# A change to a kernel

A Trainium2 kernel in raw Bass. Each change is traced through the code before it is run; then its result is given, and at the end why.

## The inputs

From the reference program:

~~~python
kernel_name = 'mk_lm_tower_d1_tok_ids256_r4_e57e85'
~~~

The reference program's inputs, by name, type and shape:

~~~text
x: int32 [32, 128]
fside_BS_continuous_positions: float32 [32, 128]
L0_tok_emb: float32 [64, 64]
L0_tok_locality_shapes: float32 [64, 4]
L0_tok_w1: float32 [128, 64, 7]
L0_tok_b1: float32 [128]
L0_tok_w2: float32 [64, 128, 5]
L0_tok_b2: float32 [64]
L0_tok_w3: float32 [1, 64, 3]
L0_tok_b3: float32 [1]
L0_tok_multiscale_widths: float32 [4]
L0_tok_scale_weights: float32 [4]
L0_attn_Wq: float32 [64, 512]
L0_attn_bq: float32 [512]
L0_attn_Wk: float32 [64, 512]
L0_attn_bk: float32 [512]
L0_attn_Wv: float32 [64, 512]
L0_attn_bv: float32 [512]
L0_attn_Wo: float32 [512, 64]
L0_attn_bo: float32 [64]
L0_ffn_Wq_pk: float32 [64, 512]
L0_ffn_pk_keys: float32 [2, 64, 8, 32]
L0_ffn_Wq: float32 [64, 512]
L0_ffn_keys_table: float32 [32768, 64]
L0_ffn_values_table: float32 [32768, 64]
L0_ffn_Wo: float32 [512, 64]
~~~

## The kernel

This version passes the check below. Parts that the changes do not touch are left out, as marked.

~~~python
import math
from contextlib import ExitStack
import numpy as np
import concourse.bass as bass
from concourse import mybir
F32 = mybir.dt.float32
I32 = mybir.dt.int32
U32 = mybir.dt.uint32
ALU = mybir.AluOpType
ACT = mybir.ActivationFunctionType
AX_X = mybir.AxisListType.X
B, S, D = 32, 128, 64
# ... lines 13 to 15 left out
NSC = 4
H = 8
LAT = 512
NK, DK = 64, 32
TOP = 16
# ... lines 21 to 26 stand in the diff
PHI_INT = 1618.0
TTT_SCALE = PHI_INT / 8.0
SIN_C = PHI * math.sqrt(2.0) * 51.85
COS_C = math.pi / PHI
ROUND = 12582912.0
TWO_PI = 6.283185
# ... lines 33 to 37 left out
LAST_RUNS = PAIRS_OF.index(1)
CONSTS = {}
_at = 0
for _name, _width in (("ident", 128), ("causal", S), ("candno", NCAND), ("headof", H), ("vocab", 1),
                      ("bytepos", 1), ("lneps", 1), ("halfpi", 1)):
# ... lines 43 to 49 stand in the diff
    p = np.arange(128)
    def put(name, value):
        a, b = CONSTS[name]
        c[:, a:b] = value
    put("ident", np.eye(128, dtype=np.float32))
# ... lines 55 to 63 left out
def build(nc, d):
    ctx = ExitStack()
    with ctx:
        def sb(name, shape, dt=F32):
            return ctx.enter_context(nc.sbuf_tensor(name, shape, dt))
        def sem(name):
            return ctx.enter_context(nc.semaphore(name))
# ... lines 71 to 78 left out
        neg_b3 = sb("neg_b3", [128, 1])
# ... lines 80 to 83 left out
        wq = sb("wq", [D + 1, LAT])
        wk = sb("wk", [D + 1, LAT])
        wv = sb("wv", [D + 1, LAT])
        wo = sb("wo", [128, 4, D])
        bo = sb("bo", [1, D])
        f_wq = sb("f_wq", [D, LAT])
        f_wpk = sb("f_wpk", [D, LAT])
        pkbd = sb("pkbd", [128, 4, 4 * NK])
        f_wo = sb("f_wo", [128, 4, D])
        ones = sb("ones", [1, 128])
        def const(name, parts=128):
            a, b = CONSTS[name]
            return cst[0:parts, a:b]
        ident = const("ident")
# ... lines 98 to 101 left out
        conv2 = sb("conv2", [C2, S + K3 - 1])
        looked = sb("looked", [128, D + 4])
        col = sb("col", [128, 24])
        (CENTER, ABSW, PHASE, ECTX, EAMP, CTX, AMP, SUM, MEAN, VAR, SD, RS, NEWT) = [
            col[:, i:i + 1] for i in range(13)]
# ... lines 107 to 120 left out
        h2 = sb("h2", [128, D])
        xc = sb("xc", [128, D])
        sq = sb("sq", [128, D])
        xn = sb("xn", [128, 128])
        xt = sb("xt", [D + 1, S])
        xt2 = sb("xt2", [D, S])
        qt = sb("qt", [128, 4, S])
        kt = sb("kt", [128, 4, S])
        vt = sb("vt", [128, LAT])
        big_a = sb("big_a", [128, H, S])
        big_b = sb("big_b", [128, H, S])
        big_c = sb("big_c", [128, H, S])
        big_d = sb("big_d", [128, H, S])
        big_i = sb("big_i", [128, H, S], I32)
        hstat = sb("hstat", [128, 4, H])
        attn_t = sb("attn_t", [128, H, S])
        ctx_t = sb("ctx_t", [128, 4, S])
# ... lines 138 to 146 left out
        picks = sb("picks", [128, H, TOP, NCAND])
        row_no = sb("row_no", [128, H, TOP])
        weight = sb("weight", [128, H, TOP])
        rows_t = sb("rows_t", [128, S], U32)
# ... lines 151 to 162 stand in the diff
        ps_s = ctx.enter_context(nc.psum_tensor("scores", [128, H, S], F32))
        ps_t = ctx.enter_context(nc.psum_tensor("turned", [128, H, S], F32))
        ps_kv = ctx.enter_context(nc.psum_tensor("kvsum", [128, S, H], F32))
        ps_conv1 = ps_a[:, 0:S]
        ps_conv2 = ps_a[0:C2, S:2 * S]
        ps_conv3 = ps_a[:, 2 * S:2 * S + 1]
        ps_look = ps_b[:, 0:D + 4]
# ... lines 170 to 214 stand in the diff
        dve_step, act_step, pool_step = sem("dve_step"), sem("act_step"), sem("pool_step")
        class Steps:
            def __init__(self, eng, own):
                self.eng, self.own, self.n = eng, own, 0
            def finish(self):
                self.settle()
                self.eng.sem_clear(self.own)
                self.n = 0
            def step(self, ins):
                ins.then_inc(self.own, 1)
                self.n += 1
            def settle(self):
                self.eng.wait_ge(self.own, self.n)
            def link(self, ins):
                self.step(ins)
                self.settle()
        weight_loads = [
# ... lines 232 to 241 left out
            (wo[:, :, :], d["wo"].rearrange("(c p) n -> p c n", p=128)), (bo[:, :], d["bo"][:, :]),
            (f_wq[:, :], d["f_wq"][:, :]), (f_wpk[:, :], d["f_wpk"][:, :]),
            (f_wo[:, :, :], d["f_wo"].rearrange("(c p) n -> p c n", p=128)),
        ]
        key_loads = [(pkbd[DK * (h % 4):DK * (h % 4 + 1), 2 * p + h // 4, NK * (h % 4):NK * (h % 4 + 1)],
# ... lines 247 to 313 stand in the diff
                act.wait_ge(turn_set, b + 1)
# ... lines 315 to 366 stand in the diff
            step, settle, link = own.step, own.settle, own.link
            V = nc.vector
            def over_keys(x):
                return x.unsqueeze(2).to_broadcast([128, H, S])
            def normalise(src, n, b):
                link(V.tensor_reduce(SUM, src, AX_X, ALU.add))
                link(V.tensor_scalar(MEAN, SUM, 1.0 / D, None, ALU.mult))
                link(V.tensor_scalar(xc[:, :], src, MEAN, None, ALU.subtract))
# ... lines 375 to 386 stand in the diff
                settle()
                for u in groups:
                    step(V.max_index(numbers[:, u, 0:8], out[:, u, 0:8], values[:, u, :]))
                    step(V.match_replace(spare[:, u, :], out[:, u, 0:8], values[:, u, :], LOWEST))
                settle()
                for u in groups:
                    step(V.max(out[:, u, 8:16], spare[:, u, :]))
                settle()
# ... lines 395 to 404 stand in the diff
                step(V.tensor_scalar(CENTER, looked[:, D:D + 1], 0.05, const("bytepos"), ALU.mult, ALU.add))
                link(V.scalar_tensor_tensor(ABSW, looked[:, D + 1:D + 2], -1.0, looked[:, D + 1:D + 2],
                                            ALU.mult, ALU.max))
                step(V.tensor_scalar(width[:, :], scale_width[:, :], ABSW, 1e-5, ALU.mult, ALU.add))
                step(V.tensor_scalar(PHASE, looked[:, D + 3:D + 4], 0.5, 0.25, ALU.mult, ALU.add))
                settle()
                step(V.reciprocal(rwidth[:, :], width[:, :]))
                dve.wait_ge(pos_in, 16 * (b + 1))
# ... lines 413 to 417 left out
                V.tensor_scalar(z[:, :, :], turn[:, :, :], -16.0, None, ALU.max).then_inc(z_set, 1)
                dve.wait_ge(z_set, b + 1)
                link(V.tensor_scalar(turn[:, :, :], z[:, :, :], PHASE, None, ALU.add))
                link(V.tensor_scalar(whole[:, :, :], turn[:, :, :], ROUND, -ROUND, ALU.add, ALU.add))
                V.tensor_tensor(turn[:, :, :], turn[:, :, :], whole[:, :, :], ALU.subtract).then_inc(turn_set, 1)
                dve.wait_ge(gate_exp, b + 1)
# ... lines 424 to 427 left out
                dve.wait_ge(gauss_done, b + 1)
                dve.wait_ge(wave_done, b + 1)
                link(V.tensor_tensor(wave[:, :, :], wave[:, :, :], gauss[:, :, :], ALU.mult))
                link(V.tensor_scalar(basis[:, :], wave[:, 0, :], coef[:, 0:1], None, ALU.mult))
                for s in range(1, NSC):
                    ins = V.scalar_tensor_tensor(basis[:, :], wave[:, s, :], coef[:, s:s + 1], basis[:, :],
                                                 ALU.mult, ALU.add)
                    if s < NSC - 1:
                        link(ins)
                ins.then_inc(amps_set, 1)
                dve.wait_ge(field_done, b + 1)
                link(V.tensor_copy(h1[:, :], ps_field))
# ... lines 440 to 445 stand in the diff
                link(V.tensor_copy(big_i[:, :, :], big_a[:, :, :]))
                link(V.tensor_tensor(big_b[:, :, :], big_i[:, :, :], big_a[:, :, :], ALU.is_gt))
                link(V.tensor_tensor(big_c[:, :, :], big_i[:, :, :], big_b[:, :, :], ALU.subtract))
                link(V.tensor_scalar(big_i[:, :, :], big_c[:, :, :], 1.0 / 3.0, 0.25, ALU.mult, ALU.add))
# ... lines 450 to 457 stand in the diff
                dve.wait_ge(exp_done, b + 1)
                link(V.tensor_reduce(hstat[:, 1, :], big_a[:, :, :], AX_X, ALU.add))
                link(V.reciprocal(hstat[:, 2, :], hstat[:, 1, :]))
                V.tensor_tensor(big_a[:, :, :], big_a[:, :, :], over_keys(hstat[:, 2, :]),
# ... lines 462 to 486 stand in the diff
                for src, dst in ((top, cand), (top_nof, cand_row)):
                    at = 0
                    for a in range(LAST_RUNS):
                        n = PAIRS_OF[a]
                        step(V.tensor_tensor(dst[:, :, at:at + n], src[:, H:2 * H, 0:n],
                                             src[:, 0:H, a:a + 1].to_broadcast([128, H, n]), ALU.add))
                        at += n
                    n = TOP - LAST_RUNS
                    step(V.tensor_tensor(dst[:, :, at:at + n], src[:, 0:H, LAST_RUNS:TOP],
                                         src[:, H:2 * H, 0:1].to_broadcast([128, H, n]), ALU.add))
                settle()
# ... lines 498 to 503 stand in the diff
                                     .to_broadcast([128, H * TOP, NCAND]),
                                     const("candno").unsqueeze(1).to_broadcast([128, H * TOP, NCAND]),
                                     ALU.is_equal))
                link(V.tensor_tensor(picks[:, :, :, :], picks[:, :, :, :],
                                     cand_row[:, :, :].unsqueeze(2).to_broadcast([128, H, TOP, NCAND]), ALU.mult))
                step(V.tensor_reduce(row_no[:, :, :].rearrange("p h r -> p (h r)"), flat, AX_X, ALU.add))
                dve.wait_ge(best_exp, b + 1)
                link(V.tensor_reduce(hstat[:, 0, :], weight[:, :, :], AX_X, ALU.add))
                link(V.reciprocal(hstat[:, 1, :], hstat[:, 0, :]))
                V.tensor_tensor(weight[:, :, :], weight[:, :, :],
                                hstat[:, 1, :].unsqueeze(2).to_broadcast([128, H, TOP]),
                                ALU.mult).then_inc(picks_set, 1)
                dve.wait_ge(picks_turned, b + 1)
                if not (isinstance(b, int) and b == 0):
# ... lines 518 to 577 stand in the diff
                ins.then_inc(conv1_sum, 1)
                mm(ps_look, onehot[:, K1 // 2:K1 // 2 + S], vocab_rows[:, :], start=True,
                   stop=True).then_inc(lookup_done, 1)
                pe.wait_ge(conv1_act, b + 1)
                for k in range(K2):
                    ins = mm(ps_conv2, w2[:, k, :], conv1[:, k:k + S], start=(k == 0), stop=(k == K2 - 1))
                ins.then_inc(conv2_sum, 1)
                pe.wait_ge(conv2_act, b + 1)
# ... lines 586 to 677 stand in the diff
    a = {k: np.asarray(v) for k, v in inputs.items()}
    consts, row_base = shape_constants()
    layout = {
        "ids": a["x"].reshape(-1),
# ... lines 682 to 712 left out
~~~

## The check

Each version is built for the chip and then run in the instruction-level simulator with its race detector on. The run must end, and the outputs must be finite and agree with the reference within bounds. A version can fail by a data race, a semaphore race, a deadlock, NaN or inf, wrong values, a read of memory that it has not written, or a refusal by the build. The simulator fills memory that was never written with NaN and refuses most reads of bytes that still belong to an earlier tile. The race detector takes semaphore waits and drains, with what follows from them, as order. Queue order serves between TensorE's matmuls and transposes, except in the row-tile case below; on another engine it does not order a compute instruction's write after an earlier compute instruction's read, whatever the distance. It also counts as data races, when nothing orders them, two engines on one PSUM bank and 32-partition quadrant, reads included; two matmuls from different row tiles of one tiling mode into one bank and quadrant; and two Pool instructions in which different Q7 cores both read or both write the same 16 partitions, the cores being counted from each operand's start partition. A wait on an engine's compute instruction covers its earlier compute instructions. Most reads of SBUF or PSUM bytes last written under another tensor's name are refused, padding included.

## Change 1, to the kernel above

~~~diff
--- before.py
+++ after.py
@@ -21,6 +21,7 @@
 ROWS = NK * NK
 GT = 16
 NG = S // GT
+LATE = (6, 7)
 KVW = 2 * D
 PHI = (1.0 + math.sqrt(5.0)) / 2.0
 PHI_INV = float(np.float32(1.0 / PHI))
@@ -43,7 +44,7 @@
     CONSTS[_name] = (_at, _at + _width)
     _at += _width
 NCONST = _at
-def slot(h):
+def score_slot(h):
     return 4 * (h % 2) + h // 2
 def shape_constants():
     c = np.zeros((128, NCONST), np.float32)
@@ -151,12 +152,19 @@
         weight_t = sb("weight_t", [128, S])
         rows_live = sb("rows_live", [128, S], U32)
         wmask = sb("wmask", [128, S, H])
-        xt2_live = sb("xt2_live", [D, S])
-        h2_live = sb("h2_live", [128, D])
+        xt2_1 = sb("xt2_1", [D, S])
+        h2_1 = sb("h2_1", [128, D])
+        xt2_2 = sb("xt2_2", [D, S])
+        h2_2 = sb("h2_2", [128, D])
         gat = sb("gat", [128, S, KVW])
         kvt = sb("kvt", [128, H, S])
         f_qt = sb("f_qt", [D, H, S])
         f_v = sb("f_v", [128, H, D])
+        f_a = sb("f_a", [128, H, S])
+        f_b = sb("f_b", [128, H, S])
+        f_stat = sb("f_stat", [128, 4, H])
+        f_t = sb("f_t", [128, H, S])
+        f_ctx = sb("f_ctx", [128, 4, S])
         out_sb = sb("out_sb", [128, D])
         ps = [ctx.enter_context(nc.psum_tensor(f"bank{i}", [128, 512], F32)) for i in range(2)]
         ps_a, ps_b = ps
@@ -170,45 +178,47 @@
         ps_field = ps_b[:, 128:128 + D]
         ps_xt = ps_b[:, 256:256 + S]
         ps_out = ps_b[:, 384:384 + D]
-        ps_no = ps_b[:, 0:128]
-        ps_w = ps_b[:, 128:256]
+        ps_no = ps_t[:, 0, :]
+        ps_w = ps_t[:, 1, :]
         ps_q = ps_s[:, 0:4, :]
         ps_k = ps_s[:, 4:8, :]
         ps_v = ps_t[:, 0:4, :].rearrange("p a b -> p (a b)")
         ps_ctx = ps_a[:, :].rearrange("p (c q) -> p c q", c=4)
         loaded = sem("loaded")
         ready = sem("ready")
-        ids_in, pos_in, stored = sem("ids_in"), sem("pos_in"), sem("stored")
+        ids_in, pos_in = sem("ids_in"), sem("pos_in")
+        stored = sem("stored")
         onehot_set, conv1_sum, lookup_done, conv1_act = (
             sem("onehot_set"), sem("conv1_sum"), sem("lookup_done"), sem("conv1_act"))
         conv2_sum, conv2_act, conv3_sum, gate_exp = (
             sem("conv2_sum"), sem("conv2_act"), sem("conv3_sum"), sem("gate_exp"))
-        looked_up = sem("looked_up")
-        z_set, turn_set, gauss_done, wave_done = sem("z_set"), sem("turn_set"), sem("gauss_done"), sem("wave_done")
+        looked_up, z_set, turn_set, gauss_done, wave_done = (
+            sem("looked_up"), sem("z_set"), sem("turn_set"), sem("gauss_done"), sem("wave_done"))
         amps_set, field_done = sem("amps_set"), sem("field_done")
+        var_set, sd_done = sem("var_set"), sem("sd_done")
         xn_set, xt_done, xt_copied = sem("xn_set"), sem("xt_done"), sem("xt_copied")
-        var_set, sd_done = sem("var_set"), sem("sd_done")
         qkv_done, q_copied, k_copied, v_copied = (
             sem("qkv_done"), sem("q_copied"), sem("k_copied"), sem("v_copied"))
-        scores_done, abs_done, shifted, exp_done = (
-            sem("scores_done"), sem("abs_done"), sem("shifted"), sem("exp_done"))
-        prob_set, damp_turn, damp_exp, damp_cos, damp_sin = (
-            sem("prob_set"), sem("damp_turn"), sem("damp_exp"), sem("damp_cos"), sem("damp_sin"))
-        damped, turned_done, turned_copied = sem("damped"), sem("turned_done"), sem("turned_copied")
+        scores_done, abs_done, scores_used, shifted, exp_done = (
+            sem("scores_done"), sem("abs_done"), sem("scores_used"), sem("shifted"), sem("exp_done"))
+        prob_set, damp_turn, damp_exp, damp_cos, damp_sin, damped = (
+            sem("prob_set"), sem("damp_turn"), sem("damp_exp"), sem("damp_cos"), sem("damp_sin"), sem("damped"))
+        turned_done, turned_copied = sem("turned_done"), sem("turned_copied")
         ctx_done, ctx_copied, out_done = sem("ctx_done"), sem("ctx_copied"), sem("out_done")
         pkq_done, pkq_copied, sim_done = sem("pkq_done"), sem("pkq_copied"), sem("sim_done")
         best_shifted, best_exp, picks_set, picks_turned = (
             sem("best_shifted"), sem("best_exp"), sem("picks_set"), sem("picks_turned"))
         rows_ready = sem("rows_ready")
         rows_taken = sem("rows_taken")
-        handed = sem("handed")
         landed = [sem(f"landed{g}") for g in range(NG)]
+        wmask_set = sem("wmask_set")
         group_used = [sem(f"group_used{g}") for g in range(NG)]
+        kept = sem("kept")
         kv_copied = sem("kv_copied")
         fq_done, fq_copied, fv_done, fv_copied = (
             sem("fq_done"), sem("fq_copied"), sem("fv_done"), sem("fv_copied"))
-        fsim_done, fshifted, fexp_done, fprob_set = (
-            sem("fsim_done"), sem("fshifted"), sem("fexp_done"), sem("fprob_set"))
+        fsim_done, fsim_used, fshifted, fexp_done, fprob_set = (
+            sem("fsim_done"), sem("fsim_used"), sem("fshifted"), sem("fexp_done"), sem("fprob_set"))
         fturned_done, fturned_copied, fctx_done, fctx_copied, fout_done, out_set = (
             sem("fturned_done"), sem("fturned_copied"), sem("fctx_done"), sem("fctx_copied"),
             sem("fout_done"), sem("out_set"))
@@ -247,67 +257,77 @@
                       d["pk"][p, h]) for p in range(2) for h in range(H)]
         N_LOADS = 16 * (len(weight_loads) + len(key_loads))
         block = ctx.enter_context(nc.Block())
+        def stages(b):
+            return {"search": b < B, "field": b < B - 1, "combine": 1 <= b <= B, "rear": 2 <= b <= B + 1}
+        FULL = {"search": True, "field": True, "combine": True, "rear": True}
+        LOOP = (2, B - 1)
+        def run_slots(eng, slot):
+            for b in range(LOOP[0]):
+                slot(b, **stages(b))
+            with eng.Fori(*LOOP) as b:
+                slot(b, **FULL)
+            for b in range(LOOP[1], B + 2):
+                slot(b, **stages(b))
         @block.sync
         def _(sp):
             def load(b):
                 sp.dma_start(ids[:, :], d["ids"][bass.ds(b * S, S)].partition_broadcast(VOCAB)).then_inc(ids_in, 16)
                 sp.dma_start(pos[:, :], d["pos"][bass.ds(b * S, S)].partition_broadcast(128)).then_inc(pos_in, 16)
-            def load_next(b):
-                sp.wait_ge(onehot_set, b)
-                sp.wait_ge(z_set, b)
-                load(b)
-            def store(b):
-                sp.wait_ge(out_set, b + 1)
-                sp.dma_start(d["out"][bass.ds(b * S, S), :], out_sb[:, :]).then_inc(stored, 16)
+            def slot(b, search, field, combine, rear):
+                if field:
+                    sp.wait_ge(onehot_set, b + 1)
+                    sp.wait_ge(z_set, b + 1)
+                    load(b + 1)
+                if rear:
+                    sp.wait_ge(out_set, b - 1)
+                    sp.dma_start(d["out"][bass.ds((b - 2) * S, S), :], out_sb[:, :]).then_inc(stored, 16)
             load(0)
             for dst, src in weight_loads:
                 sp.dma_start(dst, src).then_inc(loaded, 16)
             sp.wait_ge(ready, 1)
             for dst, src in key_loads:
                 sp.dma_start(dst, src).then_inc(loaded, 16)
-            with sp.Fori(1, B) as b:
-                load_next(b)
-                store(b - 1)
-            store(B - 1)
-            sp.wait_ge(stored, 16 * B)
+            run_slots(sp, slot)
+            sp.wait_ge(stored, 16 * (B + 1))
         @block.gpsimd
         def _(pool):
             own = Steps(pool, pool_step)
-            def gather(b):
+            def gather(b, first=False):
                 pool.wait_ge(rows_ready, b + 1)
-                if not (isinstance(b, int) and b == 0):
+                if not first:
                     for g in range(NG):
                         pool.wait_ge(landed[g], 16 * GT * b)
-                own.step(pool.tensor_tensor(rows_live[:, :], rows_t[:, :],
+                own.link(pool.tensor_tensor(rows_live[:, :], rows_t[:, :],
                                             row_base[:, :].to_broadcast([128, S]), ALU.add))
-                own.settle()
                 pool.sem_inc(rows_taken, 1)
                 for g in range(NG):
                     own.settle()
-                    if not (isinstance(b, int) and b == 0):
+                    if not first:
                         pool.wait_ge(group_used[g], b)
                     for t in range(g * GT, (g + 1) * GT):
                         pool.indirect_dma_start(
                             gat[:, t, :], None, d["table"][:, :],
                             bass.IndirectOffsetOnAxis(rows_live[:, t:t + 1], 0)).then_inc(landed[g], 16)
                 own.finish()
+            pool.sem_inc(stored, 16)
             pool.wait_ge(loaded, N_LOADS)
-            gather(0)
+            gather(0, first=True)
             with pool.Fori(1, B) as b:
                 gather(b)
         @block.scalar
         def _(act):
             own = Steps(act, act_step)
             A = nc.scalar.activation
-            def front(b):
+            def convolve(b):
                 act.wait_ge(conv1_sum, b + 1)
                 A(conv1[:, K2 // 2:K2 // 2 + S], ps_conv1, ACT.Gelu, bias=b1[:, 0:1]).then_inc(conv1_act, 1)
                 act.wait_ge(conv2_sum, b + 1)
                 A(conv2[:, K3 // 2:K3 // 2 + S], ps_conv2, ACT.Gelu, bias=b2[:, 0:1]).then_inc(conv2_act, 1)
+            def field_rest(b):
+                act.wait_ge(conv3_sum, b + 1)
+                own.step(A(ECTX, ps_conv3, ACT.Exp, scale=-1.0, bias=neg_b3[:, 0:1]))
                 act.wait_ge(looked_up, b + 1)
-                own.step(A(EAMP, looked[:, D + 2:D + 3], ACT.Exp, scale=-1.0))
-                act.wait_ge(conv3_sum, b + 1)
-                A(ECTX, ps_conv3, ACT.Exp, scale=-1.0, bias=neg_b3[:, 0:1]).then_inc(gate_exp, 1)
+                A(EAMP, looked[:, D + 2:D + 3], ACT.Exp, scale=-1.0).then_inc(gate_exp, 1)
                 act.wait_ge(z_set, b + 1)
                 own.link(A(gauss[:, :, :], z[:, :, :], ACT.Square))
                 A(gauss[:, :, :], gauss[:, :, :], ACT.Exp, scale=-0.5).then_inc(gauss_done, 1)
@@ -315,52 +335,66 @@
                 A(wave[:, :, :], turn[:, :, :], ACT.Sin, scale=TWO_PI).then_inc(wave_done, 1)
                 act.wait_ge(var_set, 2 * b + 1)
                 A(SD, VAR, ACT.Sqrt, scale=1.0 / D, bias=const("lneps")).then_inc(sd_done, 1)
-                act.wait_ge(qkv_done, b + 1)
-                A(qt[:, :, :], ps_q, ACT.Copy).then_inc(q_copied, 1)
-                A(vt[:, :], ps_v, ACT.Copy).then_inc(v_copied, 1)
-                act.wait_ge(scores_done, b + 1)
-                A(big_a[:, :, :], ps_s[:, :, :], ACT.Abs, scale=TTT_SCALE).then_inc(abs_done, 1)
-                act.wait_ge(shifted, b + 1)
-                A(big_a[:, :, :], big_d[:, :, :], ACT.Exp).then_inc(exp_done, 1)
-                act.wait_ge(prob_set, b + 1)
-                own.link(A(big_c[:, :, :], big_a[:, :, :], ACT.Square))
-                A(big_c[:, :, :], big_c[:, :, :], ACT.Exp, scale=-1.0 / PHI).then_inc(damp_exp, 1)
-                A(big_d[:, :, :], big_a[:, :, :], ACT.Sin, scale=-COS_C, bias=const("halfpi")).then_inc(damp_cos, 1)
-                act.wait_ge(damp_turn, b + 1)
-                A(big_b[:, :, :], big_b[:, :, :], ACT.Sin, scale=TWO_PI).then_inc(damp_sin, 1)
-                act.wait_ge(turned_done, b + 1)
-                A(attn_t[:, :, :], ps_t[:, :, :], ACT.Copy).then_inc(turned_copied, 1)
-                act.wait_ge(ctx_done, b + 1)
-                A(ctx_t[:, :, :], ps_ctx, ACT.Copy).then_inc(ctx_copied, 1)
-                act.wait_ge(var_set, 2 * b + 2)
-                A(SD, VAR, ACT.Sqrt, scale=1.0 / D, bias=const("lneps")).then_inc(sd_done, 1)
-                act.wait_ge(pkq_done, b + 1)
-                A(ctx_t[:, :, :], ps_ctx, ACT.Copy).then_inc(pkq_copied, 1)
-                act.wait_ge(best_shifted, b + 1)
-                A(weight[:, :, :], weight[:, :, :], ACT.Exp).then_inc(best_exp, 1)
-                own.finish()
-            def rear(b):
+            def keep_sums(r, n):
                 half = S // 2
-                for n in range(2):
-                    act.wait_ge(group_used[(n + 1) * NG // 2 - 1], b + 1)
-                    A(kvt[:, :, n * half:(n + 1) * half],
-                      ps_kv[:, n * half:(n + 1) * half, :].rearrange("p t h -> p h t"),
-                      ACT.Copy).then_inc(kv_copied, 1)
-                act.wait_ge(fv_done, b + 1)
-                A(f_v[:, :, :], ps_t[:, :, D:KVW], ACT.Copy).then_inc(fv_copied, 1)
-                act.wait_ge(fshifted, b + 1)
-                A(big_b[:, :, :], big_a[:, :, :], ACT.Exp).then_inc(fexp_done, 1)
-                act.wait_ge(fturned_done, b + 1)
-                A(attn_t[:, :, :], ps_t[:, :, :], ACT.Copy).then_inc(fturned_copied, 1)
-                act.wait_ge(fctx_done, b + 1)
-                A(ctx_t[:, :, :], ps_ctx, ACT.Copy).then_inc(fctx_copied, 1)
+                act.wait_ge(group_used[(n + 1) * NG // 2 - 1], r + 1)
+                A(kvt[:, :, n * half:(n + 1) * half],
+                  ps_kv[:, n * half:(n + 1) * half, :].rearrange("p t h -> p h t"),
+                  ACT.Copy).then_inc(kv_copied, 1)
+            def slot(b, search, field, combine, rear):
+                r = b - 2
+                if search:
+                    act.wait_ge(qkv_done, b + 1)
+                    A(qt[:, :, :], ps_q, ACT.Copy).then_inc(q_copied, 1)
+                    A(vt[:, :], ps_v, ACT.Copy).then_inc(v_copied, 1)
+                    act.wait_ge(scores_done, b + 1)
+                    A(big_a[:, :, :], ps_s[:, :, :], ACT.Abs, scale=TTT_SCALE).then_inc(abs_done, 1)
+                if rear:
+                    keep_sums(r, 0)
+                if search:
+                    act.wait_ge(shifted, b + 1)
+                    A(big_a[:, :, :], big_d[:, :, :], ACT.Exp).then_inc(exp_done, 1)
+                    act.wait_ge(prob_set, b + 1)
+                    own.link(A(big_c[:, :, :], big_a[:, :, :], ACT.Square))
+                    A(big_c[:, :, :], big_c[:, :, :], ACT.Exp, scale=-1.0 / PHI).then_inc(damp_exp, 1)
+                    act.wait_ge(damp_turn, b + 1)
+                    A(big_b[:, :, :], big_b[:, :, :], ACT.Sin, scale=TWO_PI).then_inc(damp_sin, 1)
+                    A(big_d[:, :, :], big_a[:, :, :], ACT.Sin, scale=-COS_C, bias=const("halfpi")).then_inc(damp_cos, 1)
+                if rear:
+                    keep_sums(r, 1)
+                    act.wait_ge(fv_done, r + 1)
+                    A(f_v[:, :, :], ps_t[:, :, D:KVW], ACT.Copy).then_inc(fv_copied, 1)
+                if search:
+                    act.wait_ge(turned_done, b + 1)
+                    A(attn_t[:, :, :], ps_t[:, :, :], ACT.Copy).then_inc(turned_copied, 1)
+                    act.wait_ge(ctx_done, b + 1)
+                    A(ctx_t[:, :, :], ps_ctx, ACT.Copy).then_inc(ctx_copied, 1)
+                    act.wait_ge(var_set, 2 * b + 2)
+                    A(SD, VAR, ACT.Sqrt, scale=1.0 / D, bias=const("lneps")).then_inc(sd_done, 1)
+                    act.wait_ge(pkq_done, b + 1)
+                    A(ctx_t[:, :, :], ps_ctx, ACT.Copy).then_inc(pkq_copied, 1)
+                if rear:
+                    act.wait_ge(fshifted, r + 1)
+                    A(f_b[:, :, :], f_a[:, :, :], ACT.Exp).then_inc(fexp_done, 1)
+                    act.wait_ge(fturned_done, r + 1)
+                    A(f_t[:, :, :], ps_t[:, :, :], ACT.Copy).then_inc(fturned_copied, 1)
+                    act.wait_ge(fctx_done, r + 1)
+                    A(f_ctx[:, :, :], ps_ctx, ACT.Copy).then_inc(fctx_copied, 1)
+                if field:
+                    convolve(b + 1)
+                if search:
+                    act.wait_ge(best_shifted, b + 1)
+                    A(weight[:, :, :], weight[:, :, :], ACT.Exp).then_inc(best_exp, 1)
+                if field:
+                    field_rest(b + 1)
+                if own.n:
+                    own.finish()
             act.wait_ge(loaded, N_LOADS)
             act.wait_ge(ready, 2)
-            front(0)
-            with act.Fori(1, B) as b:
-                front(b)
-                rear(b - 1)
-            rear(B - 1)
+            convolve(0)
+            field_rest(0)
+            own.finish()
+            run_slots(act, slot)
         @block.vector
         def _(dve):
             own = Steps(dve, dve_step)
@@ -375,12 +409,11 @@
                 link(V.tensor_tensor(sq[:, :], xc[:, :], xc[:, :], ALU.mult))
                 V.tensor_reduce(VAR, sq[:, :], AX_X, ALU.add).then_inc(var_set, 1)
                 dve.wait_ge(sd_done, 2 * b + n + 1)
-                link(V.reciprocal(RS, SD))
+                step(V.reciprocal(RS, SD))
                 link(V.tensor_scalar(VAR, VAR, 1.0 / D, LN_EPS, ALU.mult, ALU.add))
                 link(V.tensor_scalar(NEWT, RS, RS, VAR, ALU.mult, ALU.mult))
                 link(V.tensor_scalar(NEWT, NEWT, -0.5, 1.5, ALU.mult, ALU.add))
-                link(V.tensor_tensor(RS, RS, NEWT, ALU.mult))
-                V.tensor_scalar(xn[:, 0:D], xc[:, :], RS, None, ALU.mult).then_inc(xn_set, 1)
+                V.tensor_scalar(xn[:, 0:D], xc[:, :], RS, NEWT, ALU.mult, ALU.mult).then_inc(xn_set, 1)
             def best16(groups, values, spare, out, numbers):
                 for u in groups:
                     step(V.max(out[:, u, 0:8], values[:, u, :]))
@@ -395,10 +428,11 @@
                 for u in groups:
                     step(V.max_index(numbers[:, u, 8:16], out[:, u, 8:16], spare[:, u, :]))
                 settle()
-            def front(b):
+            def one_hot(b):
                 dve.wait_ge(ids_in, 16 * (b + 1))
                 V.tensor_scalar(onehot[:, K1 // 2:K1 // 2 + S], ids[:, :], const("vocab", VOCAB), None,
                                 ALU.is_equal).then_inc(onehot_set, 1)
+            def field(b):
                 dve.wait_ge(lookup_done, b + 1)
                 V.tensor_copy(looked[:, :], ps_look).then_inc(looked_up, 1)
                 dve.wait_ge(looked_up, b + 1)
@@ -440,6 +474,7 @@
                 normalise(h1[:, :], 0, b)
                 dve.wait_ge(xt_done, 2 * b + 1)
                 V.tensor_copy(xt[0:D, :], ps_xt[0:D, :]).then_inc(xt_copied, 1)
+            def lattice_weights(b):
                 dve.wait_ge(qkv_done, b + 1)
                 V.tensor_copy(kt[:, :, :], ps_k).then_inc(k_copied, 1)
                 dve.wait_ge(abs_done, b + 1)
@@ -450,8 +485,9 @@
                 link(V.scalar_tensor_tensor(big_b[:, :, :], big_i[:, :, :], 3.0, big_c[:, :, :],
                                             ALU.mult, ALU.is_equal))
                 link(V.tensor_scalar(big_b[:, :, :], big_b[:, :, :], PHI_INV - 1.0, 1.0, ALU.mult, ALU.add))
-                link(V.scalar_tensor_tensor(big_c[:, :, :], ps_s[:, :, :], 0.125, big_b[:, :, :],
-                                            ALU.mult, ALU.mult))
+                V.scalar_tensor_tensor(big_c[:, :, :], ps_s[:, :, :], 0.125, big_b[:, :, :],
+                                       ALU.mult, ALU.mult).then_inc(scores_used, 1)
+                dve.wait_ge(scores_used, b + 1)
                 link(V.tensor_reduce(hstat[:, 0, :], big_c[:, :, :], AX_X, ALU.max))
                 V.tensor_tensor(big_d[:, :, :], big_c[:, :, :], over_keys(hstat[:, 0, :]),
                                 ALU.subtract).then_inc(shifted, 1)
@@ -462,25 +498,29 @@
                                 ALU.mult).then_inc(prob_set, 1)
                 dve.wait_ge(prob_set, b + 1)
                 link(V.tensor_scalar(big_b[:, :, :], big_a[:, :, :], SIN_C / (2 * math.pi), None, ALU.mult))
-                link(V.tensor_scalar(attn_t[:, :, :], big_b[:, :, :], ROUND, -ROUND, ALU.add, ALU.add))
-                V.tensor_tensor(big_b[:, :, :], big_b[:, :, :], attn_t[:, :, :],
+                link(V.tensor_scalar(big_i[:, :, :].bitcast(F32), big_b[:, :, :], ROUND, -ROUND, ALU.add, ALU.add))
+                V.tensor_tensor(big_b[:, :, :], big_b[:, :, :], big_i[:, :, :].bitcast(F32),
                                 ALU.subtract).then_inc(damp_turn, 1)
+            def damp(b):
                 dve.wait_ge(damp_exp, b + 1)
                 dve.wait_ge(damp_sin, b + 1)
                 link(V.tensor_tensor(big_b[:, :, :], big_b[:, :, :], big_c[:, :, :], ALU.mult))
                 dve.wait_ge(damp_cos, b + 1)
                 link(V.tensor_tensor(big_b[:, :, :], big_b[:, :, :], big_d[:, :, :], ALU.add))
                 V.tensor_tensor(big_a[:, :, :], big_a[:, :, :], big_b[:, :, :], ALU.mult).then_inc(damped, 1)
+            def second_norm(b):
                 dve.wait_ge(out_done, b + 1)
                 link(V.tensor_tensor(h2[:, :], h1[:, :], ps_out, ALU.add))
                 normalise(h2[:, :], 1, b)
                 dve.wait_ge(xt_done, 2 * b + 2)
                 V.tensor_copy(xt2[:, :], ps_xt[0:D, :]).then_inc(xt_copied, 1)
+            sims = big_b[:, :, :].rearrange("p h s -> p (h s)").rearrange("p (u k) -> p u k", k=NK)
+            spare = big_c[:, :, :].rearrange("p h s -> p (h s)").rearrange("p (u k) -> p u k", k=NK)
+            def best_of_sides(b):
                 dve.wait_ge(sim_done, b + 1)
-                sims = big_b[:, :, :].rearrange("p h s -> p (h s)").rearrange("p (u k) -> p u k", k=NK)
-                spare = big_c[:, :, :].rearrange("p h s -> p (h s)").rearrange("p (u k) -> p u k", k=NK)
                 link(V.tensor_copy(big_b[:, :, :], ps_s[:, :, :]))
                 best16(range(2 * H), sims, spare, top, top_no)
+            def best_pairs(b):
                 step(V.tensor_copy(top_nof[:, 0:H, :], top_no[:, 0:H, :]))
                 step(V.tensor_scalar(top_nof[:, H:2 * H, :], top_no[:, H:2 * H, :], float(NK), None, ALU.mult))
                 settle()
@@ -498,6 +538,7 @@
                 best16(range(H), cand, cand2, best, best_no)
                 V.tensor_tensor(weight[:, :, :], best[:, :, :], best[:, :, 0:1].to_broadcast([128, H, TOP]),
                                 ALU.subtract).then_inc(best_shifted, 1)
+            def row_numbers(b):
                 link(V.tensor_copy(best_nof[:, :, :], best_no[:, :, :]))
                 flat = picks[:, :, :, :].rearrange("p h r c -> p (h r) c")
                 link(V.tensor_tensor(flat, best_nof[:, :, :].rearrange("p h r -> p (h r)").unsqueeze(2)
@@ -518,60 +559,86 @@
                     dve.wait_ge(rows_taken, b)
                 step(V.tensor_copy(weight_t[:, :], ps_w))
                 V.tensor_copy(rows_t[:, :], ps_no).then_inc(rows_ready, 1)
-                own.finish()
-            def rear(b):
-                dve.wait_ge(fq_done, b + 1)
-                V.tensor_scalar(f_qt[:, :, :], ps_s[0:D, :, :], 0.125, None, ALU.mult).then_inc(fq_copied, 1)
-                dve.wait_ge(fsim_done, b + 1)
-                link(V.tensor_tensor(big_c[:, :, :], ps_s[:, :, :],
-                                     const("causal").unsqueeze(1).to_broadcast([128, H, S]), ALU.add))
-                link(V.tensor_reduce(hstat[:, 0, :], big_c[:, :, :], AX_X, ALU.max))
-                V.tensor_tensor(big_a[:, :, :], big_c[:, :, :], over_keys(hstat[:, 0, :]),
-                                ALU.subtract).then_inc(fshifted, 1)
-                dve.wait_ge(fexp_done, b + 1)
-                link(V.tensor_reduce(hstat[:, 1, :], big_b[:, :, :], AX_X, ALU.add))
-                link(V.reciprocal(hstat[:, 2, :], hstat[:, 1, :]))
-                V.tensor_tensor(big_a[:, :, :], big_b[:, :, :], over_keys(hstat[:, 2, :]),
-                                ALU.mult).then_inc(fprob_set, 1)
-                dve.wait_ge(fout_done, b + 1)
-                if not (isinstance(b, int) and b == 0):
-                    dve.wait_ge(stored, 16 * b)
-                V.tensor_tensor(out_sb[:, :], h2_live[:, :], ps_out, ALU.add).then_inc(out_set, 1)
-                own.finish()
-            def hand_over(b):
-                dve.wait_ge(rows_ready, b + 1)
-                if not (isinstance(b, int) and b == 0):
-                    dve.wait_ge(out_set, b)
-                step(V.tensor_copy(h2_live[:, :], h2[:, :]))
-                step(V.tensor_copy(xt2_live[:, :], xt2[:, :]))
-                V.tensor_tensor(wmask[:, :, :], weight_t[:, :].unsqueeze(2).to_broadcast([128, S, H]),
-                                const("headof").unsqueeze(1).to_broadcast([128, S, H]),
-                                ALU.mult).then_inc(handed, 1)
+            def slot(b, search, field_, combine, rear):
+                r = b - 2
+                if rear:
+                    step(V.tensor_copy(h2_2[:, :], h2_1[:, :]))
+                    step(V.tensor_copy(xt2_2[:, :], xt2_1[:, :]))
+                    settle()
+                if combine:
+                    step(V.tensor_copy(h2_1[:, :], h2[:, :]))
+                    step(V.tensor_copy(xt2_1[:, :], xt2[:, :]))
+                if rear or combine:
+                    settle()
+                    dve.sem_inc(kept, 1)
+                if search:
+                    lattice_weights(b)
+                if combine:
+                    if not (isinstance(b, int) and b == 1):
+                        dve.wait_ge(group_used[NG - 1], b - 1)
+                    V.tensor_tensor(wmask[:, :, :], weight_t[:, :].unsqueeze(2).to_broadcast([128, S, H]),
+                                    const("headof").unsqueeze(1).to_broadcast([128, S, H]),
+                                    ALU.mult).then_inc(wmask_set, 1)
+                if search:
+                    damp(b)
+                if rear:
+                    dve.wait_ge(fq_done, r + 1)
+                    V.tensor_scalar(f_qt[:, :, :], ps_s[0:D, :, :], 0.125, None, ALU.mult).then_inc(fq_copied, 1)
+                if search:
+                    second_norm(b)
+                if rear:
+                    dve.wait_ge(fsim_done, r + 1)
+                    V.tensor_tensor(f_b[:, :, :], ps_s[:, :, :],
+                                    const("causal").unsqueeze(1).to_broadcast([128, H, S]),
+                                    ALU.add).then_inc(fsim_used, 1)
+                    dve.wait_ge(fsim_used, r + 1)
+                    link(V.tensor_reduce(f_stat[:, 0, :], f_b[:, :, :], AX_X, ALU.max))
+                    V.tensor_tensor(f_a[:, :, :], f_b[:, :, :], over_keys(f_stat[:, 0, :]),
+                                    ALU.subtract).then_inc(fshifted, 1)
+                if search:
+                    best_of_sides(b)
+                if rear:
+                    dve.wait_ge(fexp_done, r + 1)
+                    link(V.tensor_reduce(f_stat[:, 1, :], f_b[:, :, :], AX_X, ALU.add))
+                    link(V.reciprocal(f_stat[:, 2, :], f_stat[:, 1, :]))
+                    V.tensor_tensor(f_a[:, :, :], f_b[:, :, :], over_keys(f_stat[:, 2, :]),
+                                    ALU.mult).then_inc(fprob_set, 1)
+                if field_:
+                    one_hot(b + 1)
+                if search:
+                    best_pairs(b)
+                if rear:
+                    dve.wait_ge(fout_done, r + 1)
+                    dve.wait_ge(stored, 16 * (r + 1))
+                    V.tensor_tensor(out_sb[:, :], h2_2[:, :], ps_out, ALU.add).then_inc(out_set, 1)
+                    dve.wait_ge(out_set, r + 1)
+                if search:
+                    row_numbers(b)
+                if field_:
+                    field(b + 1)
                 own.finish()
             step(V.memset(onehot[:, :], 0.0))
             step(V.memset(conv1[:, :], 0.0))
+            step(V.memset(conv2[:, :], 0.0))
             step(V.memset(xn[:, :], 0.0))
-            step(V.memset(conv2[:, :], 0.0))
             step(V.memset(xt[D:D + 1, :], 1.0))
             step(V.memset(ones[:, :], 1.0))
             V.memset(pkbd[:, :, :], 0.0).then_inc(ready, 1)
             dve.wait_ge(loaded, N_LOADS)
             step(V.tensor_tensor(scale_w2[:, :], scale_weight[:, :], scale_weight[:, :], ALU.mult))
             V.tensor_scalar(neg_b3[:, :], b3[:, :], -1.0, None, ALU.mult).then_inc(ready, 1)
+            settle()
+            one_hot(0)
+            field(0)
             own.finish()
-            front(0)
-            hand_over(0)
-            with dve.Fori(1, B) as b:
-                front(b)
-                rear(b - 1)
-                hand_over(b)
-            rear(B - 1)
+            run_slots(dve, lambda b, search, field, combine, rear: slot(b, search, field, combine, rear))
         @block.tensor
         def _(pe):
             mm = nc.tensor.matmul
+            turn_ = nc.tensor.transpose
             def fixed_wait_first():
                 pe.wait_ge(ready, 2)
-            def front(b):
+            def convolve(b):
                 pe.wait_ge(onehot_set, b + 1)
                 for k in range(K1):
                     ins = mm(ps_conv1, w1[:, k, :], onehot[:, k:k + S], start=(k == 0), stop=(k == K1 - 1))
@@ -586,92 +653,120 @@
                 for k in range(K3):
                     ins = mm(ps_conv3, conv2[:, k:k + S], w3[:, k:k + 1], start=(k == 0), stop=(k == K3 - 1))
                 ins.then_inc(conv3_sum, 1)
+            def field_rest(b):
                 pe.wait_ge(amps_set, b + 1)
                 mm(ps_field, basis[:, :], amps[:, :], start=True, stop=True).then_inc(field_done, 1)
                 pe.wait_ge(xn_set, 2 * b + 1)
-                nc.tensor.transpose(ps_xt, xn[:, :], ident).then_inc(xt_done, 1)
-                pe.wait_ge(xt_copied, 2 * b + 1)
-                for c in range(4):
-                    mm(ps_q[:, c, :], wq[:, 128 * c:128 * (c + 1)], xt[:, :], start=True, stop=True)
-                    mm(ps_k[:, c, :], wk[:, 128 * c:128 * (c + 1)], xt[:, :], start=True, stop=True)
-                mm(ps_v, xt[:, :], wv[:, :], start=True, stop=True).then_inc(qkv_done, 1)
-                pe.wait_ge(q_copied, b + 1)
-                pe.wait_ge(k_copied, b + 1)
-                for h in range(H):
-                    at = D * (h % 2)
-                    ins = mm(ps_s[:, slot(h), :], qt[at:at + D, h // 2, :], kt[at:at + D, h // 2, :],
-                             start=True, stop=True)
-                ins.then_inc(scores_done, 1)
-                pe.wait_ge(v_copied, b + 1)
-                pe.wait_ge(damped, b + 1)
-                for h in range(H):
-                    ins = nc.tensor.transpose(ps_t[:, h, :], big_a[:, slot(h), :], ident)
-                ins.then_inc(turned_done, 1)
-                pe.wait_ge(turned_copied, b + 1)
-                for h in range(H):
-                    at = D * (h % 2)
-                    ins = mm(ps_ctx[at:at + D, h // 2, :], vt[:, D * h:D * (h + 1)], attn_t[:, h, :],
-                             start=True, stop=True)
-                ins.then_inc(ctx_done, 1)
-                pe.wait_ge(ctx_copied, b + 1)
-                for c in range(4):
-                    mm(ps_out, ctx_t[:, c, :], wo[:, c, :], start=(c == 0), stop=False)
-                mm(ps_out, ones[:, :], bo[:, :], start=False, stop=True).then_inc(out_done, 1)
-                pe.wait_ge(xn_set, 2 * b + 2)
-                nc.tensor.transpose(ps_xt, xn[:, :], ident).then_inc(xt_done, 1)
-                pe.wait_ge(xt_copied, 2 * b + 2)
-                for c in range(4):
-                    ins = mm(ps_ctx[:, c, :], f_wpk[:, 128 * c:128 * (c + 1)], xt2[:, :], start=True, stop=True)
-                ins.then_inc(pkq_done, 1)
-                pe.wait_ge(pkq_copied, b + 1)
-                for c in range(4):
-                    ins = mm(ps_s[:, 2 * c:2 * c + 2, :].rearrange("p a b -> p (a b)"), ctx_t[:, c, :],
-                             pkbd[:, c, :], start=True, stop=True)
-                ins.then_inc(sim_done, 1)
-                pe.wait_ge(picks_set, b + 1)
-                nc.tensor.transpose(ps_no, row_no[:, :, :].rearrange("p h r -> p (h r)"), ident)
-                nc.tensor.transpose(ps_w, weight[:, :, :].rearrange("p h r -> p (h r)"),
-                                    ident).then_inc(picks_turned, 1)
-            def rear(b):
-                fixed_wait_first()
-                pe.wait_ge(handed, b + 1)
-                for h in range(H):
-                    ins = mm(ps_s[0:D, h, :], f_wq[:, D * h:D * (h + 1)], xt2_live[:, :], start=True, stop=True)
-                ins.then_inc(fq_done, 1)
-                for g in range(NG):
+                turn_(ps_xt, xn[:, :], ident).then_inc(xt_done, 1)
+            def sum_rows(b, groups):
+                for g in groups:
                     pe.wait_ge(landed[g], 16 * GT * (b + 1))
                     for t in range(g * GT, (g + 1) * GT):
                         ins = mm(ps_kv[:, t, :], gat[:, t, :], wmask[:, t, :], start=True, stop=True)
                     ins.then_inc(group_used[g], 1)
-                pe.wait_ge(kv_copied, 2 * b + 2)
-                for h in range(H):
-                    ins = nc.tensor.transpose(ps_t[:, h, :], kvt[:, h, :], ident)
-                ins.then_inc(fv_done, 1)
-                pe.wait_ge(fq_copied, b + 1)
-                for h in range(H):
-                    ins = mm(ps_s[:, h, :], f_qt[:, h, :], kvt[0:D, h, :], start=True, stop=True)
-                ins.then_inc(fsim_done, 1)
-                pe.wait_ge(fv_copied, b + 1)
-                pe.wait_ge(fprob_set, b + 1)
-                for h in range(H):
-                    ins = nc.tensor.transpose(ps_t[:, h, :], big_a[:, h, :], ident)
-                ins.then_inc(fturned_done, 1)
-                pe.wait_ge(fturned_copied, b + 1)
-                for h in range(H):
-                    at = D * (h % 2)
-                    ins = mm(ps_ctx[at:at + D, h // 2, :], f_v[:, h, :], attn_t[:, h, :], start=True, stop=True)
-                ins.then_inc(fctx_done, 1)
-                pe.wait_ge(fctx_copied, b + 1)
-                for c in range(4):
-                    ins = mm(ps_out, ctx_t[:, c, :], f_wo[:, c, :], start=(c == 0), stop=(c == 3))
-                ins.then_inc(fout_done, 1)
+            def slot(b, search, field, combine, rear):
+                r = b - 2
+                if search:
+                    pe.wait_ge(xt_copied, 2 * b + 1)
+                    for c in range(4):
+                        mm(ps_q[:, c, :], wq[:, 128 * c:128 * (c + 1)], xt[:, :], start=True, stop=True)
+                        mm(ps_k[:, c, :], wk[:, 128 * c:128 * (c + 1)], xt[:, :], start=True, stop=True)
+                    mm(ps_v, xt[:, :], wv[:, :], start=True, stop=True).then_inc(qkv_done, 1)
+                    pe.wait_ge(q_copied, b + 1)
+                    pe.wait_ge(k_copied, b + 1)
+                    for h in range(H):
+                        at = D * (h % 2)
+                        ins = mm(ps_s[:, score_slot(h), :], qt[at:at + D, h // 2, :], kt[at:at + D, h // 2, :],
+                                 start=True, stop=True)
+                    ins.then_inc(scores_done, 1)
+                if rear:
+                    sum_rows(r, LATE)
+                    if search:
+                        pe.wait_ge(v_copied, b + 1)
+                    pe.wait_ge(kv_copied, 2 * r + 2)
+                    for h in range(H):
+                        ins = turn_(ps_t[:, h, :], kvt[:, h, :], ident)
+                    ins.then_inc(fv_done, 1)
+                    fixed_wait_first()
+                    if search:
+                        pe.wait_ge(scores_used, b + 1)
+                    pe.wait_ge(kept, b)
+                    for h in range(H):
+                        ins = mm(ps_s[0:D, h, :], f_wq[:, D * h:D * (h + 1)], xt2_2[:, :], start=True, stop=True)
+                    ins.then_inc(fq_done, 1)
+                    pe.wait_ge(fv_copied, r + 1)
+                if search:
+                    pe.wait_ge(v_copied, b + 1)
+                    pe.wait_ge(damped, b + 1)
+                    for h in range(H):
+                        ins = turn_(ps_t[:, h, :], big_a[:, score_slot(h), :], ident)
+                    ins.then_inc(turned_done, 1)
+                    pe.wait_ge(turned_copied, b + 1)
+                    for h in range(H):
+                        at = D * (h % 2)
+                        ins = mm(ps_ctx[at:at + D, h // 2, :], vt[:, D * h:D * (h + 1)], attn_t[:, h, :],
+                                 start=True, stop=True)
+                    ins.then_inc(ctx_done, 1)
+                    pe.wait_ge(ctx_copied, b + 1)
+                    for c in range(4):
+                        mm(ps_out, ctx_t[:, c, :], wo[:, c, :], start=(c == 0), stop=False)
+                    mm(ps_out, ones[:, :], bo[:, :], start=False, stop=True).then_inc(out_done, 1)
+                if rear:
+                    pe.wait_ge(fq_copied, r + 1)
+                    for h in range(H):
+                        ins = mm(ps_s[:, h, :], f_qt[:, h, :], kvt[0:D, h, :], start=True, stop=True)
+                    ins.then_inc(fsim_done, 1)
+                if search:
+                    pe.wait_ge(xn_set, 2 * b + 2)
+                    turn_(ps_xt, xn[:, :], ident).then_inc(xt_done, 1)
+                    pe.wait_ge(xt_copied, 2 * b + 2)
+                    for c in range(4):
+                        ins = mm(ps_ctx[:, c, :], f_wpk[:, 128 * c:128 * (c + 1)], xt2[:, :], start=True, stop=True)
+                    ins.then_inc(pkq_done, 1)
+                    pe.wait_ge(pkq_copied, b + 1)
+                    if rear:
+                        pe.wait_ge(fsim_used, r + 1)
+                    else:
+                        pe.wait_ge(scores_used, b + 1)
+                    for c in range(4):
+                        ins = mm(ps_s[:, 2 * c:2 * c + 2, :].rearrange("p a b -> p (a b)"), ctx_t[:, c, :],
+                                 pkbd[:, c, :], start=True, stop=True)
+                    ins.then_inc(sim_done, 1)
+                if rear:
+                    pe.wait_ge(fprob_set, r + 1)
+                    for h in range(H):
+                        ins = turn_(ps_t[:, h, :], f_a[:, h, :], ident)
+                    ins.then_inc(fturned_done, 1)
+                    pe.wait_ge(fturned_copied, r + 1)
+                    for h in range(H):
+                        at = D * (h % 2)
+                        ins = mm(ps_ctx[at:at + D, h // 2, :], f_v[:, h, :], f_t[:, h, :], start=True, stop=True)
+                    ins.then_inc(fctx_done, 1)
+                    pe.wait_ge(fctx_copied, r + 1)
+                    for c in range(4):
+                        ins = mm(ps_out, f_ctx[:, c, :], f_wo[:, c, :], start=(c == 0), stop=(c == 3))
+                    ins.then_inc(fout_done, 1)
+                early = [g for g in range(NG) if g not in LATE]
+                if combine:
+                    pe.wait_ge(wmask_set, b)
+                    sum_rows(b - 1, early[:-1])
+                if field:
+                    if rear:
+                        pe.wait_ge(out_set, r + 1)
+                    convolve(b + 1)
+                if search:
+                    pe.wait_ge(picks_set, b + 1)
+                    turn_(ps_no, row_no[:, :, :].rearrange("p h r -> p (h r)"), ident)
+                    turn_(ps_w, weight[:, :, :].rearrange("p h r -> p (h r)"), ident).then_inc(picks_turned, 1)
+                if combine:
+                    sum_rows(b - 1, early[-1:])
+                if field:
+                    field_rest(b + 1)
             pe.wait_ge(loaded, N_LOADS)
             pe.wait_ge(ready, 2)
-            front(0)
-            with pe.Fori(1, B) as b:
-                front(b)
-                rear(b - 1)
-            rear(B - 1)
+            convolve(0)
+            field_rest(0)
+            run_slots(pe, slot)
 def kernel(**inputs):
     import concourse.bacc as bacc
     from concourse.bass_utils import run_bass_kernel_spmd as run
~~~

### Trace

1. The diff in order.
- `LATE = (6, 7)`; `slot` renamed `score_slot`.
- New SBUF: `xt2_1/2`, `h2_1/2`, `f_a`, `f_b`, `f_stat`, `f_t`, `f_ctx`.
- `ps_no`, `ps_w` move from `ps_b` to `ps_t[:, 0, :]`, `ps_t[:, 1, :]`.
- New semaphores `scores_used`, `fsim_used`, `wmask_set`, `kept`; `handed` goes.
- `stages`/`run_slots`: slots 0, 1 unrolled, 2..30 in `Fori`, then 31, 32, 33.
- SP: load b+1 and store b-2. Pool: `sem_inc(stored, 16)`, flag `first`.
- ACT, DVE, PE: front and rear split and interleaved per slot.
- `normalise`: RS unsettled, NEWT used as a second scalar. `big_i` bitcast replaces `attn_t` as scratch.

2. Space and PSUM shape. The added SBUF is about 15 KiB per partition, and left-out lines prevent a total. `ps_s`, `ps_t` and `ps_kv` are 8*128*4 = 4096 bytes, two banks each; with `bank0` and `bank1` that makes eight, as before.

3. `normalise`: `step(V.reciprocal(RS, SD))` is followed by `link(VAR...)`, whose settle covers both. NEWT reads RS and VAR after it. `xn` is xc*RS*NEWT, the same product. The overwrite of VAR follows `sd_done`. Closed.

4. `stored`: can different increments meet one wait? At r=0 DVE waits 16, which only Pool's increment can supply, since store 0 needs `out_set` 1, which comes after that wait. At r=1 it waits 32: Pool plus store 0. The end is 16*33 with 32 stores. Closed.

5. `kept` goes up once per slot from 1 to 33, so in slot b it becomes b; PE's `pe.wait_ge(kept, b)` is right. `h2_2`, `xt2_2` are copied from the `_1` tensors and settled before those are rewritten. The first write of `h2_1` is slot 1, its first read slot 2. PE's read of the older `xt2_2` is ordered by `fq_done`.

6. `wmask` and gathers. At b=2, DVE waits `group_used[7]` >= 1, which PE raises in `sum_rows(0, LATE)` in slot 2. At b=1 there is no earlier reader. Pool's gather(b) group 6 waits for PE's late groups of b-1 in slot b+1; PE reaches those before any wait on gather(b). No cycle.

7. `ps_kv`: groups 0-3 fill bank one, 4-7 bank two. `keep_sums(r, 0)` waits `group_used[3]` and reads bank one while PE writes groups 6 and 7 in bank two. The next writes follow `kv_copied` 2r+2. Closed.

8. Deadlock in a full slot. PE: scores, late groups, fv, fq, `damped`, ctx, out, fsim, xt, pkq, sim, rear, convolve, picks. DVE: lattice, wmask, damp, fq copy, second norm, fsim, best, fprob, one_hot, pairs, out, row numbers, field. ACT gives `damp_cos` before `keep_sums(r, 1)`, which needs only group 7. `fsim_used` comes after DVE's `xt_copied`, which needs PE's transpose, issued before PE waits on `fsim_used`. ACT reaches `convolve(b+1)` before `best_exp`, and PE's convolve needs only `out_set` and `onehot_set`. It drains.

9. `ps_s`: fq waits `scores_used`, fsim waits `fq_copied`, sim waits `fsim_used`, or `scores_used` in slots 0 and 1. The next slot's q/k waits `xt_copied`, later on DVE than the sims copy. In slot 32, with no search, fq is guarded by `kept` 32. Closed.

10. `ps_a`, `ps_b`: `convolve(b+1)` follows `pkq_copied`/`fctx_copied`, and `out_set` where rear holds. The read of `ps_out` in the second norm is ordered by `xn_set`. The conv3 read by ACT precedes its `turned_copied`, which PE awaits before rewriting `ps_a`. Closed.

11. `ps_t` in a middle slot, say 5. The picks write `ps_t` bank one after `fturned_copied`; DVE reads it in `row_numbers(5)`: `step(V.tensor_copy(weight_t[:, :], ps_w))`, `V.tensor_copy(rows_t[:, :], ps_no)`. PE's next write is `ps_v` in slot 6, after `xt_copied` 2*6+1, raised by DVE in `field(6)` after those copies. A wait on an engine's compute instruction covers its earlier compute instructions, so this closes.

12. `ps_t` in the last slots: does the same order hold where search and field are off? `stages(31)` has field False, and `stages(32)` has search False, combine and rear True. In slot 31 PE issues `turn_(ps_no...)`, `turn_(ps_w...)` with `picks_turned` 32, then `sum_rows(30, [5])`; `field_rest` is skipped. In slot 32 it goes straight to rear with r=30: `sum_rows(30, LATE)`, no `v_copied`, `pe.wait_ge(kv_copied, 62)`, then `turn_(ps_t[:, h, :], kvt[:, h, :], ident)` for h=0..7. h=0 and h=1 overwrite exactly `ps_no` and `ps_w`.

13. What could order DVE's reads in `row_numbers(31)` before that? The `landed[5..7]` waits ask 256*31, met by gather(30), which starts from `rows_ready` 31, not 32. `kv_copied` 62 comes from ACT's `keep_sums(30, 0)` and `(30, 1)`, which wait only on `group_used[3]` and `group_used[7]`, raised by PE. ACT's last DVE wait before them is `best_shifted` 32, which precedes the reads. `fixed_wait_first` asks `ready` 2, long met. `kept` 32 would cover the reads, but it stands after the fv transposes.

14. So the transposes in slot 32 and the two DVE copies are unordered. The bytes are the same, and a PE write against a VectorE read on one bank and quadrant is also what the Trainium skill, under PSUM, calls a collision. DVE additionally waits `rows_taken` 31 before the copies. Timing probably lets the copies finish first, but a detector based on semaphore order does not take that as order.

15. Remaining buffers. `kvt`, `f_v`, `f_t`, `f_ctx` are rewritten by ACT after PE increments later than their reads. `f_a` is rewritten after `fout_done`, `f_b` by ACT after `fshifted` and by DVE after its own settles. `big_a` is rewritten by ACT after `scores_done` of the next slot. `weight_t` is read into `wmask` after `own.finish()`. These close.

16. Weighing: counts and waits in the steady loop hold, and no cycle is seen. The one fault is in the drain, slot 32, where the search stage that carried the `xt_copied` wait is absent while the picks now live in `ps_t`. It is independent of schedule for an order-based detector. The forecast is a data race on `ps_t` between PE's fv transposes and DVE's copies of `ps_w` and `ps_no`.

Verdict before the run: it fails with a data race (chance of passing: 10 in 100).

### Result

The version failed with a data race.

~~~text
PsumBankConflict: PSUM bank conflict (core 0): PE WRITE(turned) and the earlier DVE READ(turned) both use PSUM bank 4, partitions 0-31, and nothing orders them: the earlier instruction is DVE instruction #7410 and engine PE is only synchronized with DVE instructions through #7408.
Prior Instruction I-2519 : DVE TensorCopy out=[dt.uint32@rows_t_set:[[128, 128], [1, 128]]] in=[dt.float32@turned_set:[[1024, 128], [1, 128]]]  update:S[rows_ready]++1
Current Instruction I-3470 :  PE Matmult wait:S[kv_copied]>=62 out=[dt.float32@turned_set:[[1024, 128], [1, 128]]] in=[dt.float32@cst_set:[[318, 128], [1, 128]], dt.float32@kvt_set:[[1024, 128], [1, 128]]] start_tensor_calc=True stop_tensor_calc=True is_transpose=True tile_size=(128, 128) tile_position=(0, 0) 
~~~

## Trying a fix

Steps 12 to 14 found this fault. DVE #7410, I-2519, is the `rows_t` copy in `row_numbers(31)`. PE I-3470, behind `kv_copied` 62, is the slot 32 transpose into `ps_t`, whose order with DVE ends at #7408. The repair must supply `kept` 32 before it; `rows_ready` b would never reach 33 in slot 33.

~~~diff
--- before.py
+++ after.py
@@ -684,4 +684,5 @@
                     if search:
                         pe.wait_ge(v_copied, b + 1)
+                    pe.wait_ge(kept, b)
                     pe.wait_ge(kv_copied, 2 * r + 2)
                     for h in range(H):
@@ -691,5 +692,4 @@
                     if search:
                         pe.wait_ge(scores_used, b + 1)
-                    pe.wait_ge(kept, b)
                     for h in range(H):
                         ins = mm(ps_s[0:D, h, :], f_wq[:, D * h:D * (h + 1)], xt2_2[:, :], start=True, stop=True)
~~~

DVE raises `kept` b after settling copies issued behind `row_numbers(b - 1)`, so the moved wait covers both reads of `ps_t`, and it still stands before the reads of `xt2_2`. DVE needs nothing from PE's slot b to raise it, so no cycle arises; the count reaches 33 in slot 33. Counts and space stay as they were. The remaining risk is a fault hidden in the rest of slots 32 and 33, where PSUM reuse appears covered by `fprob_set`, `fturned_copied` and `kept`, or wrong values. Chance of passing: 88 in 100.

The patched version passed the check.

The run confirms the moved wait for the simulator; the patched version was not run on a chip. It cures the fault: the transposes now follow both DVE copies. "The repair must supply `kept` 32" is too strong: any wait reaching behind the `rows_t` copy would do. Slots with search lose no overlap, since `k_copied` already follows `kept`; in slot 33 the transposes now also await the previous `out_sb` write.

## Why change 1 failed

The rule comes from the check and from the Trainium skill's PSUM page: two engines on one bank and quadrant must be ordered. Before the change the two regions stood in `ps_b`. In the loop PE's next write there, `ps_out` in `rear(b - 1)`, came after `fq_copied`, which DVE raises after the copies of `front(b)`. A chip would be exposed too, by collision or overwritten row numbers, if the accesses met (not run).

The trace in hindsight. Step 13 excluded each wait that could have ordered the pair, and it already noted that `kept` covers the reads and stands too late; the patched version moves just that wait.

Step 8: "PE's convolve needs only `out_set` and `onehot_set`" is false. The printed lines also wait `conv1_act` and `conv2_act`, both raised in ACT's `convolve(b+1)`, so the absence of a cycle stands.

Step 15: "`f_a` is rewritten after `fout_done`" is false for the `fprob_set` write, which follows `fexp_done` and precedes `fout_done` in the same slot.

The patched version passing settles the doubts on `ps_s`, `kept`, `stored`, space and deadlock, for the simulator. Step 2 had left the SBUF total open, because lines are left out. Step 14's guess that the copies run first agrees with the message's order.

To carry over. When a software pipeline switches stages off in its drain slots, and a PSUM region gains a new user, list for each drain slot the waits that vanish with the missing stage and check that the next write of that bank still waits for its last reader.
